# Spreading the first layer norm over the attention steps of the vector engine, and splitting its modulated rows into high and low parts in a separate step

A Trainium2 kernel in raw Bass, reviewed for correctness before it was run.

## The reference

~~~python
import numpy as np
import jax
import jax.numpy as jnp
def _softmax(x, axis=-1):
    return jax.nn.softmax(x, axis=axis)
def _gelu(x):
    return jax.nn.gelu(x, approximate=True)
def _silu(x):
    return jax.nn.silu(x)
def _sigmoid(x):
    return jax.nn.sigmoid(x)
def _layernorm(x, axis=-1, eps=1e-05):
    m = jnp.mean(x, axis=axis, keepdims=True)
    v = jnp.var(x, axis=axis, keepdims=True)
    return (x - m) / jnp.sqrt(v + eps)
def _scatter_add(tgt, idx, src, axis=0):
    return tgt.at[idx].add(src)
def _segment_sum(src, seg, n):
    return jax.ops.segment_sum(src, seg, n)
kernel_name = 'mk_adaln_d1_jaxref_r8_dc5eee'
def setup_inputs(seed: int=0):
    np.random.seed(seed)
    _w = jnp.asarray
    def _L0_attn_setup():
        import jax, jax.numpy as jnp
        import numpy as np
        B, S, H_DIM = (2, 256, 256)
        N_HEADS, D_HEAD = (16, 128)
        key = jax.random.key(seed)
        k1, k2, k3 = jax.random.split(key, 3)
        x = jax.random.normal(k1, (B, S, H_DIM), dtype=jnp.float32)
        w_qkv = jax.random.normal(k2, (H_DIM, 3 * N_HEADS * D_HEAD), dtype=jnp.float32) * 0.02
        w_o = jax.random.normal(k3, (N_HEADS * D_HEAD, H_DIM), dtype=jnp.float32) * 0.02
        return {'x': x, 'w_qkv': w_qkv, 'w_o': w_o}
    _L0_attn_in = _L0_attn_setup()
    def _L0_ffn_setup():
        import jax, jax.numpy as jnp
        import numpy as np
        B, L, D = (2, 128, 256)
        E, K = (8, 2)
        H, HS = (176, 352)
        key = jax.random.key(seed)
        ks = jax.random.split(key, 9)
        s = 0.02
        return {'x': jax.random.normal(ks[0], (B, L, D), dtype=jnp.float32), 'gate_w': jax.random.normal(ks[1], (E, D), dtype=jnp.float32) * s, 'w_gate': jax.random.normal(ks[2], (E, D, H), dtype=jnp.float32) * s, 'w_up': jax.random.normal(ks[3], (E, D, H), dtype=jnp.float32) * s, 'w_down': jax.random.normal(ks[4], (E, H, D), dtype=jnp.float32) * s, 'shgate_w': jax.random.normal(ks[5], (D,), dtype=jnp.float32) * s, 'shw_gate': jax.random.normal(ks[6], (D, HS), dtype=jnp.float32) * s, 'shw_up': jax.random.normal(ks[7], (D, HS), dtype=jnp.float32) * s, 'shw_down': jax.random.normal(ks[8], (HS, D), dtype=jnp.float32) * s}
    _L0_ffn_in = _L0_ffn_setup()
    _L0_c = _w((lambda *s: np.random.randn(*s).astype(np.float32) * 0.05)(8, 256))
    _L0_wmod = _w((lambda *s: np.random.randn(*s).astype(np.float32) * 0.05)(256, 6 * 256) * 256 ** (-0.5))
    _d = {'L0_attn_x': _L0_attn_in['x'], 'L0_attn_w_qkv': _L0_attn_in['w_qkv'], 'L0_attn_w_o': _L0_attn_in['w_o'], 'L0_ffn_gate_w': _L0_ffn_in['gate_w'], 'L0_ffn_w_gate': _L0_ffn_in['w_gate'], 'L0_ffn_w_up': _L0_ffn_in['w_up'], 'L0_ffn_w_down': _L0_ffn_in['w_down'], 'L0_ffn_shgate_w': _L0_ffn_in['shgate_w'], 'L0_ffn_shw_gate': _L0_ffn_in['shw_gate'], 'L0_ffn_shw_up': _L0_ffn_in['shw_up'], 'L0_ffn_shw_down': _L0_ffn_in['shw_down'], 'L0_c': _L0_c, 'L0_wmod': _L0_wmod}
    _x0 = _d['L0_attn_x']
    _d['L0_attn_x'] = jax.random.normal(jax.random.fold_in(jax.random.key(seed), 1), (8, 256, 256), dtype=_x0.dtype)
    del _x0
    return _d
def reference(L0_attn_x, L0_attn_w_qkv, L0_attn_w_o, L0_ffn_gate_w, L0_ffn_w_gate, L0_ffn_w_up, L0_ffn_w_down, L0_ffn_shgate_w, L0_ffn_shw_gate, L0_ffn_shw_up, L0_ffn_shw_down, L0_c, L0_wmod):
    def _L0_attn_ref(x, w_qkv, w_o):
        import jax, jax.numpy as jnp
        import numpy as np
        B, S, H_DIM = (2, 256, 256)
        N_HEADS, D_HEAD = (16, 128)
        b, s, _ = x.shape
        qkv = jnp.einsum('bsh,hf->bsf', x, w_qkv)
        qkv = qkv.reshape(b, s, 3, N_HEADS, D_HEAD)
        q, k, v = (qkv[:, :, 0], qkv[:, :, 1], qkv[:, :, 2])
        q = q.transpose(0, 2, 1, 3)
        k = k.transpose(0, 2, 1, 3)
        v = v.transpose(0, 2, 1, 3)
        scores = jnp.einsum('bhqd,bhkd->bhqk', q, k) / jnp.sqrt(jnp.float32(D_HEAD))
        probs = jax.nn.softmax(scores, axis=-1)
        values = jnp.einsum('bhqk,bhkd->bhkd', probs, v)
        values = values.transpose(0, 2, 1, 3).reshape(b, s, N_HEADS * D_HEAD)
        out = jnp.einsum('bsf,fh->bsh', values, w_o)
        return out
    def _L0_ffn_ref(x, gate_w, w_gate, w_up, w_down, shgate_w, shw_gate, shw_up, shw_down):
        import jax, jax.numpy as jnp
        import numpy as np
        B, L, D = (2, 128, 256)
        E, K = (8, 2)
        H, HS = (176, 352)
        b, l, d = x.shape
        xf = x.reshape(-1, d)
        logits = jnp.einsum('td,ed->te', xf.astype(jnp.float32), gate_w)
        probs = jax.nn.softmax(logits.astype(jnp.float32), axis=-1)
        weights, indices = jax.lax.top_k(probs, K)
        weights = (weights / weights.sum(-1, keepdims=True)).astype(x.dtype)
        onehot = jax.nn.one_hot(indices, E, dtype=x.dtype)
        combine = jnp.einsum('tk,tke->te', weights, onehot)
        g = jnp.einsum('td,edh->teh', xf, w_gate)
        u = jnp.einsum('td,edh->teh', xf, w_up)
        h = jax.nn.silu(g) * u
        out = jnp.einsum('teh,ehd,te->td', h.astype(jnp.float32), w_down.astype(jnp.float32), combine.astype(jnp.float32))
        sgate = jax.nn.sigmoid(xf @ shgate_w)[:, None]
        sh = jax.nn.silu(xf @ shw_gate) * (xf @ shw_up) @ shw_down
        out = out + (sgate * sh).astype(jnp.float32)
        return out.astype(x.dtype).reshape(b, l, d)
    x = L0_attn_x
    mod = (_silu(L0_c) @ L0_wmod).reshape(L0_c.shape[0], 6, 1, -1)
    sa, ca, ga, sb, cb, gb = (mod[:, 0], mod[:, 1], mod[:, 2], mod[:, 3], mod[:, 4], mod[:, 5])
    ga = (2 * (ga >= 0) - 1) * jnp.maximum(jnp.abs(ga), 0.25)
    gb = (2 * (gb >= 0) - 1) * jnp.maximum(jnp.abs(gb), 0.25)
    h = _layernorm(x, axis=-1) * (1 + ca) + sa
    x = x + ga * _L0_attn_ref(h, L0_attn_w_qkv, L0_attn_w_o)
    h = _layernorm(x, axis=-1) * (1 + cb) + sb
    x = x + gb * _L0_ffn_ref(h, L0_ffn_gate_w, L0_ffn_w_gate, L0_ffn_w_up, L0_ffn_w_down, L0_ffn_shgate_w, L0_ffn_shw_gate, L0_ffn_shw_up, L0_ffn_shw_down)
    return x
_drawn_inputs = setup_inputs
def setup_inputs(seed=0):
    import zlib
    import numpy as np
    out = dict(_drawn_inputs(seed))
    spreads = {}
    factors = {'L0_ffn_gate_w': 8.0,
     'L0_ffn_w_gate': 8.0,
     'L0_ffn_w_up': 8.0,
     'L0_ffn_w_down': 8.0,
     'L0_ffn_shgate_w': 8.0,
     'L0_ffn_shw_gate': 8.0,
     'L0_ffn_shw_up': 8.0,
     'L0_ffn_shw_down': 8.0}
    for name, (base, spread) in spreads.items():
        noise = np.random.default_rng([zlib.crc32(name.encode()), seed]).standard_normal(out[name].shape)
        drawn = base * np.exp(spread * noise) if base else spread * noise
        out[name] = jnp.asarray(drawn.astype(out[name].dtype))
    for name, factor in factors.items():
        out[name] = (out[name] * factor).astype(out[name].dtype)
    return out
~~~

## The kernel before

This version passed the check below.

Parts that the change does not touch are left out, as marked.

~~~python
from contextlib import ExitStack
import concourse.bass as bass
from concourse import mybir
P = 128
ALU = mybir.AluOpType
ACT = mybir.ActivationFunctionType
F32 = mybir.dt.float32
I32 = mybir.dt.int32
F32R = mybir.dt.float32r
AX_X = mybir.AxisListType.X
LN_EPS = 1e-5
NEWTON = 3
LN_LINKS = 5 + 3 * NEWTON
GATE_MIN = 0.25
SA, CA, GA, SB, CB, GB = range(6)
def adaln_block(nc, x, w_qkv, w_o, gate_w, w_gate, w_up, w_down, shgate_w, shw_gate, shw_up,
                shw_down, cond, wmod, ident_in, spread_in, order_in, out):
    B, S, D = x.shape
    HD = w_o.shape[0]
    DH = P
    NH = HD // DH
    DC = D // P
    TT = S // P
    E, _, H = w_gate.shape
    HS = shw_gate.shape[1]
    NF = E * H + HS
    FT = -(-NF // P)
    FE = E * H // P
    NT = 512
    TILES = B * S // NT
    TPT = NT // P
    BPT = NT // S
    SCALE = float(DH) ** -0.5
    G = E + 1
    GP = G + G % 2
    UNITS = B * NH
    SLOTS = 4
# ... lines 38 to 40 left out
    with ctx:
        keep, early, late = ctx.enter_context(ExitStack()), ExitStack(), ExitStack()
        top = {}
        def sb(where, name, shape, dt=F32):
# ... lines 45 to 49 left out
            return where.enter_context(nc.sbuf_tensor(name, shape, dt))
# ... lines 51 to 56 left out
        def sem(name):
            return ctx.enter_context(nc.semaphore(name))
# ... lines 59 to 113 left out
        HEAD_BYTES = 3 * D * 4
# ... lines 115 to 149 left out
        def small(n):
            a = off[0]
            off[0] += n
            return late_small[:, a:a + n]
        order = small(TPT * E).rearrange("p (t e) -> p t e", t=TPT)
        lg = small(TPT * GP).rearrange("p (t e) -> p t e", t=TPT)
# ... lines 156 to 163 left out
        stats2 = small(TPT * 6).rearrange("p (t e) -> p t e", t=TPT)
        mv2 = small(TPT * 2).rearrange("p (t e) -> p t e", t=TPT)
        rstd2 = small(TPT)
        rtmp2 = small(TPT)
        assert off[0] <= 1024
        bank = [ctx.enter_context(nc.psum_tensor(f"bank{i}", [P, 512], F32)) for i in range(8)]
        qk_ps = [bank[i][:].rearrange("p (a s) -> p a s", a=2) for i in (0, 1)]
        s_ps = [bank[i][:].rearrange("p (t s) -> p t s", t=TT) for i in (2, 3)]
        v_ps = [bank[i][:].rearrange("p (a s) -> p a s", a=2) for i in (4, 5)]
        acc = bank[6][:].rearrange("p (c s) -> p c s", c=DC)
        tr = bank[7][:].rearrange("p (c s) -> p c s", c=2)
        cst_in = sem("cst_in")
        wmod_in = [sem(f"wmod_in{i}") for i in range(2)]
# ... lines 177 to 181 left out
        mod_ready = sem("mod_ready")
        x_in = sem("x_in")
        xres_in = sem("xres_in")
        w_in = [sem(f"w_in{i}") for i in range(SLOTS)]
        w_hi_done = sem("w_hi_done")
        w_lo_done = sem("w_lo_done")
        ln_chain = sem("ln_chain")
        xn_done = sem("xn_done")
        xn_tr = sem("xn_tr")
        hn_done = sem("hn_done")
        h_hi_done = sem("h_hi_done")
        h_lo_done = sem("h_lo_done")
        qk_made = sem("qk_made")
        qk_hi_done = sem("qk_hi_done")
        qk_lo_done = sem("qk_lo_done")
        v_made = sem("v_made")
        s_made = sem("s_made")
        smax_done = sem("smax_done")
# ... lines 200 to 226 left out
        d_lo_done = sem("d_lo_done")
        ln2_chain = sem("ln2_chain")
        xn2_done = sem("xn2_done")
        xn2_tr = sem("xn2_tr")
        h2_done = sem("h2_done")
        h2_hi_done = sem("h2_hi_done")
        h2_lo_done = sem("h2_lo_done")
        lg_made = sem("lg_made")
        gate_chain = sem("gate_chain")
        gate_sub = sem("gate_sub")
        gate_exp = sem("gate_exp")
        comb_done = sem("comb_done")
        comb_tr = sem("comb_tr")
        combT_done = sem("combT_done")
        g_made = sem("g_made")
        u_made = sem("u_made")
        c_made = sem("c_made")
        silu_done = sem("silu_done")
        fu_done = sem("fu_done")
        fc_done = sem("fc_done")
        f_hi_done = sem("f_hi_done")
        f_lo_done = sem("f_lo_done")
        d_made = sem("d_made")
        y2_done = sem("y2_done")
        y2_tr = sem("y2_tr")
        x2_done = sem("x2_done")
        out_done = sem("out_done")
        def f32(ap):
            return ap.bitcast(F32)
        x_v = x.rearrange("b (t p) d -> b p t d", p=P)
        out_v = out.rearrange("b (t p) d -> p (b t) d", p=P)
        wqkv_v = w_qkv.rearrange("(c p) (a h d) -> h p a c d", p=P, a=3, h=NH)
        wo_v = w_o.rearrange("(h p) n -> h p n", p=P)
        MODS = 6 * DC
        LAG = dict(scores=1, smax=1, exp=2, qsum_p=3, v=4, qsum=5, vals=5, split=6, wo=7)
        STEP_Y = LAG["wo"]
        STEP_LN, STEP_YT, STEP_X1, STEP_XT, STEP_HN = STEP_Y + 1, STEP_Y + 2, STEP_Y + 3, STEP_Y + 4, STEP_Y + 5
        def turn(b, h, lag, stage):
            bb, g = (b, h - lag) if h >= lag else (b - 1, h - lag + NH)
            if not isinstance(b, int) or (0 <= bb < B):
                stage(bb, g, bb * NH + g)
        def wait(eng, s, value):
            if not isinstance(value, int) or value > 0:
                eng.wait_ge(s, value)
        ROWS_STEP, LOGITS_STEP, COMB_STEP, FFN_STEP = 1, 2, 3, 4
        NORM2_STEP = 0
        GROUP_BLOCK, GROUP_BLOCKS = 5, 3
        assert FFN_STEP + GROUP_BLOCK >= STEP_YT and GROUP_BLOCK + GROUP_BLOCKS * (TILES - 1) <= FT
        def group_stages(j, *stages):
            g, k = divmod(j - GROUP_BLOCK, GROUP_BLOCKS)
            if 0 <= g < TILES - 1:
                stages[k](g + 1)
        def rows_parts(t):
            if isinstance(t, int) and t == 0:
                return h2_hi0, h2_lo0
            q = bass.ds(t * NT - NT, NT)
            return h2_hi[:, :, q], h2_lo[:, :, q]
        def rows_bank(g):
            return 5 if g else 0
        block = ctx.enter_context(nc.Block())
        @block.sync
        def _(sp):
            sp.dma_start(ident[:], ident_in).then_inc(cst_in, 16)
            sp.dma_start(c_sb, cond).then_inc(cst_in, 16)
            wmod_v = wmod.rearrange("(c p) n -> p c n", p=P)
            sp.dma_start(wmod_sb[:, :, 0:2 * D], wmod_v[:, :, 0:2 * D]).then_inc(wmod_in[0], 16)
            sp.dma_start(x_ln[:], x_v[0]).then_inc(x_in, 16)
            def head_weights(h):
                if h >= SLOTS:
                    sp.wait_ge(w_lo_done, h - SLOTS + 1)
                slot = wraw[:, h % SLOTS, :]
                dst = slot[:, 0:3 * D].rearrange("p (a c d) -> p a c d", a=3, c=DC)
                for a in range(3):
# ... lines 300 to 304 left out
            sp.dma_start(x_res[:], x_v[0]).then_inc(xres_in, 16)
            for h in range(2, NH):
                head_weights(h)
                if h == SLOTS:
                    sp.wait_ge(xn_done, 1)
                    sp.dma_start(x_ln[:], x_v[1]).then_inc(x_in, 16)
            with sp.Fori(1, B - 1) as b:
                sp.wait_ge(xn_done, b + 1)
                sp.dma_start(x_ln[:], x_v[b + 1]).then_inc(x_in, 16)
                sp.wait_ge(x1_done, b)
                sp.dma_start(x_res[:], x_v[b]).then_inc(xres_in, 16)
            sp.wait_ge(xn_done, B)
            sp.dma_start(x_ln[:], x_v[B - 1]).then_inc(x_in, 16)
            sp.wait_ge(x1_done, B - 1)
            sp.dma_start(x_res[:], x_v[B - 1]).then_inc(xres_in, 16)
            def feature_weights(raw, w, shw):
# ... lines 321 to 323 left out
                sp.dma_start(raw[:, :, E * H:NF], shw.rearrange("(c p) h -> p c h", p=P)).then_inc(fw_in, 16)
            sp.wait_ge(v_made, UNITS - NH + graw_heads)
            feature_weights(graw, w_gate, shw_gate)
            sp.wait_ge(h_lo_done, B + 1)
            sp.dma_start(gw_sb[0:E, :], gate_w).then_inc(small_in, 16)
            sp.dma_start(gw_sb[E:G, :], shgate_w.rearrange("(a d) -> a d", a=1)).then_inc(small_in, 16)
            sp.dma_start(order, order_in.rearrange("p (t e) -> p t e", t=TPT)).then_inc(rank_in, 16)
            sp.wait_ge(v_made, UNITS - NH + uraw_heads)
            feature_weights(uraw, w_up, shw_up)
            sp.wait_ge(v_made, UNITS - NH + draw_heads)
            sp.dma_start(draw[:, 0:FE, :], w_down.rearrange("e h d -> (e h) d").rearrange(
                "(j p) d -> p j d", p=P)).then_inc(dw_in, 16)
# ... lines 336 to 338 left out
            sp.dma_start(draw[0:HS - full * P, FE + full, :], shw_down[full * P:HS, :]).then_inc(dw_in, 16)
            sp.wait_ge(v_made, UNITS)
            sp.dma_start(spread_raw[:], spread_in).then_inc(spread_in_done, 16)
            with sp.Fori(0, TILES) as t:
                sp.wait_ge(x2_done, t + 1)
                sp.dma_start(out_v[:, bass.ds(t * TPT, TPT), :], x2[:]).then_inc(out_done, 16)
            sp.wait_ge(out_done, 16 * TILES)
        @block.tensor
        def _(pe):
            def three(dst, lhs, rhs, start, stop, skip=False):
                n = len(lhs)
                for k in range(n):
                    for m, (i, j) in enumerate(((0, 0), (1, 0), (0, 1))):
                        mm = nc.tensor.matmul(dst, lhs[k][i], rhs[k][j], start=start and k == 0 and m == 0,
                                              stop=stop and k == n - 1 and m == 2, skip_group_check=skip)
                return mm
            pe.wait_ge(cst_in, 32)
            for c in range(DC):
# ... lines 357 to 367 left out
            def x_transposes(b):
                pe.wait_ge(xn_done, b + 1)
                if not isinstance(b, int) or b >= 2:
                    pe.wait_ge(x1_done, b - 1)
                elif b == 1:
                    pe.wait_ge(mod_ready, 1)
                for c in range(DC):
                    for t in range(TT):
                        mm = nc.tensor.transpose(tr[:, c, t * P:(t + 1) * P], xn[:, t, c * P:(c + 1) * P], ident[:])
                mm.then_inc(xn_tr, 1)
            def y_transposes(b):
                pe.wait_ge(y_done, b + 1)
                pe.wait_ge(hn_done, b + 2)
                if isinstance(b, int) and b == B - 1:
                    pe.wait_ge(combT_done, 1)
# ... lines 383 to 386 left out
            def queries_keys(b, g, u):
                if isinstance(b, int) and b == 0:
                    pe.wait_ge(w_lo_done, g + 1)
                if g == 0:
                    pe.wait_ge(h_lo_done, b + 1)
                wait(pe, qk_lo_done, u - 1)
                for a in range(2):
                    mm = three(qk_ps[g % 2][:, a, :],
# ... lines 395 to 400 left out
            def scores(b, g, u):
                r = g % 2
                pe.wait_ge(qk_lo_done, u + 1)
                wait(pe, exp_done, u - 1)
                for t in range(TT):
                    q = slice(t * P, (t + 1) * P)
# ... lines 407 to 409 left out
            def values(b, g, u):
                r = g % 2
                if isinstance(b, int) and u == 0:
                    pe.wait_ge(ones_done, 1)
                wait(pe, vals_done, u - 1)
                three(v_ps[r][:, 0, :], [(wq_hi[:, g, 2, c, :], wq_lo[:, g, 2, c, :]) for c in range(DC)],
                      act_rows(b), True, True)
                pe.wait_ge(psum_lo_done, u + 1)
                nc.tensor.matmul(v_ps[r][:, 1, :], ones[:], psum_hi[:, r, :], start=True, stop=False)
                nc.tensor.matmul(v_ps[r][:, 1, :], ones[:], psum_lo[:, r, :], start=False,
                                 stop=True).then_inc(v_made, 1)
            def project(b, g, u):
                if g == 0:
                    wait(pe, y_done, b)
                pe.wait_ge(o_lo_done, u + 1)
                for c in range(DC):
# ... lines 426 to 440 left out
            for h in range(NH):
                step(0, h)
                if h == 1:
                    pe.wait_ge(hn_done, 1)
                    modulations(1, bank[7], range(2 * DC, MODS))
            with pe.Fori(1, B) as b:
# ... lines 447 to 450 left out
            def gate_weights():
                pe.wait_ge(small_in, 32)
                pe.wait_ge(hn_done, B + 1)
                for c in range(DC):
                    mm = nc.tensor.transpose(bank[7][:, c * GP:c * GP + G], gw_sb[:, c * P:(c + 1) * P],
# ... lines 456 to 567 left out
        def _(act):
# ... lines 569 to 578 left out
            def split_qk(b, g, u):
                act.wait_ge(qk_made, u + 1)
                wait(act, s_made, u - 1)
                copy(qk_hi[:, g % 2], qk_ps[g % 2]).then_inc(qk_hi_done, 1)
            def exponentials(b, g, u):
                r = g % 2
                wait(act, psum_done, u - 1)
                act.wait_ge(nmax_done, u + 1)
                for t in range(TT):
                    e = nc.scalar.activation(probs[:, r, t, :], s_ps[r][:, t, :], ACT.Exp,
                                             bias=nmax[:, r, t:t + 1], scale=SCALE,
                                             accum_out=rsum[:, r, t:t + 1])
                e.then_inc(exp_done, 1)
            def split_psum(b, g, u):
                wait(act, v_made, u - 1)
                act.wait_ge(psum_done, u + 1)
                copy(psum_hi[:, g % 2, :], psum[:, g % 2, :]).then_inc(psum_hi_done, 1)
            def query_sums(b, g, u):
                wait(act, vals_done, u - 1)
                act.wait_ge(v_made, u + 1)
                copy(qsum[:, g % 2, :], v_ps[g % 2][:, 1, :]).then_inc(qsum_done, 1)
            def split_values(b, g, u):
                wait(act, wo_done, u - 1)
                act.wait_ge(vals_done, u + 1)
                copy(o_hi[:, g % 2, :], vals[:, g % 2, :]).then_inc(o_hi_done, 1)
            def step(b, h):
# ... lines 605 to 608 left out
                turn(b, h, LAG["qsum_p"], split_psum)
                if isinstance(b, int) and b == 0 and h + 3 < NH:
                    split_head(h + 3)
            split_head(0)
            split_head(1)
            split_head(2)
            for h in range(NH):
                step(0, h)
            with act.Fori(1, B) as b:
                for h in range(NH):
                    step(b, h)
            def split_down(j):
# ... lines 621 to 641 left out
            def product_hi(i, j, first):
                n = rows_of[j]
                act.wait_ge(fc_done, i + 1)
                if not first or i >= 2:
                    act.wait_ge(d_made, i - 1)
                r = j % 2
                copy(f_hi[0:n, j % 2, :], fu[0:n, r, :]).then_inc(f_hi_done, 1)
            def silu(i, j, first):
                n = rows_of[j]
                act.wait_ge(g_made, i + 1)
                if not first or i:
                    act.wait_ge(fu_done, i)
                nc.scalar.activation(fs[0:n, :], bank[0][0:n, :], ACT.Silu).then_inc(silu_done, 1)
# ... lines 655 to 657 left out
                if k == ROWS_STEP:
                    rows2_hi(0)
                    split_features(0)
                if k == LOGITS_STEP:
                    gates_exp(0)
                    split_features(1)
                if k == COMB_STEP:
                    split_down(0)
                    comb_out(0)
                    act.wait_ge(spread_in_done, 16)
                    copy(spread[:], spread_raw[:]).then_inc(spread_done, 1)
                j = k - FFN_STEP
                if j >= 0:
                    if j:
                        product_hi(j - 1, j - 1, True)
                    silu(j, j, True)
                    if j + 2 < FT:
                        split_features(j + 2)
                    if j + 1 < FT:
                        split_down(j + 1)
                    group_stages(j, rows2_hi, gates_exp, comb_out)
            with act.Fori(1, TILES) as t:
                for j in range(FT):
                    i = t * FT + j
                    product_hi(i - 1, (j - 1) % FT, False)
                    silu(i, j, False)
            product_hi(TILES * FT - 1, FT - 1, False)
        @block.vector
        def _(dve):
            def lo(dst, src, hi):
                return nc.vector.tensor_tensor(dst, src, f32(hi), ALU.subtract)
            chains = {}
            def link(s, ins):
                chains[s.name] = chains.get(s.name, 0) + 1
                ins.then_inc(s, 1)
                dve.wait_ge(s, chains[s.name])
            def counted(s, base):
                n = [0]
                def link(ins):
                    n[0] += 1
                    ins.then_inc(s, 1)
                    dve.wait_ge(s, base + n[0])
                return link
            def deviation(link, v, y, t):
                ts, stt = nc.vector.tensor_scalar, nc.vector.scalar_tensor_tensor
                link(ts(v, v, LN_EPS, None, ALU.add))
                link(ts(t.bitcast(I32), v.bitcast(I32), 1, None, ALU.arith_shift_right))
                link(ts(y.bitcast(I32), t.bitcast(I32), -1.0, float(0x5F3759DF), ALU.mult, ALU.add))
                for _ in range(NEWTON):
                    link(stt(t, y, -0.5, y, ALU.mult, ALU.mult))
                    link(nc.vector.tensor_tensor(t, t, v, ALU.mult))
                    link(stt(y, t, 1.5, y, ALU.add, ALU.mult))
            link(mod_chain, nc.vector.memset(mod[:], 0.0))
            def gate(k, src):
                sgn, mag = mtmp[:, 0], mtmp[:, 1]
                link(mod_chain, nc.vector.tensor_scalar(sgn, src, 0.0, 2.0, ALU.is_ge, ALU.mult))
                link(mod_chain, nc.vector.tensor_scalar(sgn, sgn, -1.0, None, ALU.add))
                link(mod_chain, nc.vector.tensor_tensor(mag, sgn, src, ALU.mult))
                link(mod_chain, nc.vector.tensor_scalar(mag, mag, GATE_MIN, None, ALU.max))
                link(mod_chain, nc.vector.tensor_tensor(mod[:, k, :, 0:B], sgn, mag, ALU.mult))
            def normalise(b):
                link = counted(ln_chain, LN_LINKS * b)
                dve.wait_ge(x_in, 16 * (b + 1))
                for t in range(TT):
                    st = nc.vector.bn_stats(stats[:, t, :], x_ln[:, t, :])
                link(st)
                nc.vector.memset(rtmp[:], 0.0)
                for t in range(TT):
                    st = nc.vector.bn_aggr(mv[:, t, :], stats[:, t, :])
                link(st)
                deviation(link, mv[:, :, 1], rstd[:], rtmp[:])
                if not isinstance(b, int) or b:
                    dve.wait_ge(xn_tr, b)
                for t in range(TT):
                    st = nc.vector.tensor_scalar(xn[:, t, :], x_ln[:, t, :], mv[:, t, 0:1], rstd[:, t:t + 1],
                                                 ALU.subtract, ALU.mult)
                st.then_inc(xn_done, 1)
            def modulate(b):
                dve.wait_ge(xn_tr, b + 1)
                q = bass.ds((b % 2) * S, S)
                for c in range(DC):
                    args = (tr[:, c, :], mod[:, CA, c, bass.ds(b, 1)], mod[:, SA, c, bass.ds(b, 1)])
                    nc.vector.tensor_scalar(h_next[:, c, :], *args, ALU.mult, ALU.add)
                    if c == 0 and (not isinstance(b, int) or b >= 2):
                        dve.wait_ge(v_made, (b - 1) * NH)
                    m = nc.vector.tensor_scalar(h_hi[:, c, q], *args, ALU.mult, ALU.add)
                m.then_inc(hn_done, 1)
                dve.wait_ge(hn_done, b + 1)
                lo(h_lo[:, :, q], h_next[:], h_hi[:, :, q]).then_inc(h_lo_done, 1)
            normalise(0)
            dve.wait_ge(mod_made, 1)
            mps = bank[1][:, 0:MODS * B].rearrange("p (k c b) -> p k c b", k=6, c=DC)
            link(mod_chain, nc.vector.tensor_copy(mod[:, SA, :, 0:B], mps[:, SA]))
            link(mod_chain, nc.vector.tensor_scalar(mod[:, CA, :, 0:B], mps[:, CA], 1.0, None, ALU.add))
            modulate(0)
            nc.vector.tensor_scalar(ones[:], ident[:], 0.0, 1.0, ALU.mult, ALU.add).then_inc(ones_done, 1)
            def split_qk(b, g, u):
                dve.wait_ge(qk_hi_done, u + 1)
                lo(qk_lo[:, g % 2], qk_ps[g % 2], qk_hi[:, g % 2]).then_inc(qk_lo_done, 1)
            def row_max(b, g, u):
                r = g % 2
                dve.wait_ge(s_made, u + 1)
                nc.vector.tensor_reduce(smax[:, r, :], s_ps[r], AX_X, ALU.max).then_inc(smax_done, 1)
                dve.wait_ge(smax_done, u + 1)
                nc.vector.tensor_scalar(nmax[:, r, :], smax[:, r, :], -SCALE, None, ALU.mult).then_inc(nmax_done, 1)
            def row_inverse(b, g, u):
                dve.wait_ge(exp_done, u + 1)
                nc.vector.reciprocal(rinv[:, g % 2, :], rsum[:, g % 2, :]).then_inc(rinv_done, 1)
            def half_sum(b, g, u):
                r = g % 2
                dve.wait_ge(rinv_done, u + 1)
                nc.vector.tensor_scalar(psum_half[:, r, :], probs[:, r, 0, :], rinv[:, r, 0:1], None,
                                        ALU.mult).then_inc(half_done, 1)
            def full_sum(b, g, u):
                r = g % 2
                wait(dve, psum_lo_done, u - 1)
                dve.wait_ge(half_done, u + 1)
                nc.vector.scalar_tensor_tensor(psum[:, r, :], probs[:, r, 1, :], rinv[:, r, 1:2],
                                               psum_half[:, r, :], ALU.mult, ALU.add).then_inc(psum_done, 1)
            def times_v(b, g, u):
                r = g % 2
                wait(dve, o_lo_done, u - 1)
                dve.wait_ge(qsum_done, u + 1)
                nc.vector.tensor_tensor(vals[:, r, :], v_ps[r][:, 0, :], qsum[:, r, :],
                                        ALU.mult).then_inc(vals_done, 1)
            def gated_output(b):
                dve.wait_ge(wo_done, (b + 1) * NH)
                wait(dve, y_tr, b)
                for c in range(DC):
                    m = nc.vector.tensor_scalar(yT[:, c, :], acc[:, c, :], mod[:, GA, c, bass.ds(b, 1)],
                                                None, ALU.mult)
                m.then_inc(y_done, 1)
            def residual1(b):
                dve.wait_ge(y_tr, b + 1)
                dve.wait_ge(xres_in, 16 * (b + 1))
                nc.vector.tensor_tensor(x1[:, bass.ds(TT * b, TT), :], x_res[:], tr, ALU.add).then_inc(x1_done, 1)
            def other_modulations():
                dve.wait_ge(mod_made, 2)
                mps2 = bank[7][:, 0:MODS * B].rearrange("p (k c b) -> p k c b", k=6, c=DC)
                link(mod_chain, nc.vector.tensor_copy(mod[:, SB, :, 0:B], mps2[:, SB]))
                link(mod_chain, nc.vector.tensor_scalar(mod[:, CB, :, 0:B], mps2[:, CB], 1.0, None, ALU.add))
                gate(GA, mps2[:, GA])
                gate(GB, mps2[:, GB])
                nc.vector.memset(mtmp[:, 0, 0, 0:1], 0.0).then_inc(mod_ready, 1)
            def step(b, h):
                last = isinstance(b, int) and b == B
                some = not (isinstance(b, int) and b == 0)
                if some and h == STEP_Y:
                    gated_output(b - 1)
                turn(b, h, LAG["qsum_p"], row_inverse)
                turn(b, h, LAG["vals"], times_v)
                turn(b, h, LAG["qsum_p"], half_sum)
                turn(b, h, LAG["qsum_p"], full_sum)
                turn(b, h, LAG["smax"], row_max)
                turn(b, h, 0, split_qk)
                if not some and h == 2:
                    other_modulations()
                if some and h == STEP_X1:
                    residual1(b - 1)
                if not last and h == STEP_LN:
                    normalise(b + 1)
                if not last and h == STEP_HN:
                    modulate(b + 1)
            for h in range(NH):
                step(0, h)
            with dve.Fori(1, B) as b:
                for h in range(NH):
                    step(b, h)
            def normalise2(g):
                rows = x1[:, g * TPT:(g + 1) * TPT, :]
                dve.wait_ge(x1_done, BPT * (g + 1))
                for t in range(TPT):
                    st = nc.vector.bn_stats(stats2[:, t, :], rows[:, t, :])
                link(ln2_chain, st)
                for t in range(TPT):
                    st = nc.vector.bn_aggr(mv2[:, t, :], stats2[:, t, :])
                link(ln2_chain, st)
                deviation(lambda ins: link(ln2_chain, ins), mv2[:, :, 1], rstd2, rtmp2)
                if g:
                    dve.wait_ge(xn2_tr, g)
                for t in range(TPT):
                    st = nc.vector.tensor_scalar(xn2[:, t, :], rows[:, t, :], mv2[:, t, 0:1],
                                                 rstd2[:, t:t + 1], ALU.subtract, ALU.mult)
                st.then_inc(xn2_done, 1)
            def modulate2(g):
                dve.wait_ge(xn2_tr, g + 1)
                if g:
                    dve.wait_ge(h2_hi_done, g)
                for c in range(DC):
                    for k in range(BPT):
                        b, q = g * BPT + k, slice(k * S, (k + 1) * S)
                        m = nc.vector.tensor_scalar(h2[:, c, q], bank[rows_bank(g) + c][:, q], mod[:, CB, c, b:b + 1],
                                                    mod[:, SB, c, b:b + 1], ALU.mult, ALU.add)
                m.then_inc(h2_done, 1)
                dve.wait_ge(h2_hi_done, g + 1)
                hi, low = rows_parts(g)
                lo(low[:], h2[:], hi[:]).then_inc(h2_lo_done, 1)
            def wide(ap, n=E):
                return ap.unsqueeze(2).to_broadcast([P, TPT, n])
            def expert_weights(g):
                tt, ts, red = nc.vector.tensor_tensor, nc.vector.tensor_scalar, nc.vector.tensor_reduce
                dve.wait_ge(lg_made, g + 1)
                logit = bank[7][:, 0:TPT * GP].rearrange("p (t e) -> p t e", t=TPT)
                link(gate_chain, red(m1, logit[:, :, 0:E], AX_X, ALU.max))
                link(gate_chain, tt(pe_[:, :, 0:E], logit[:, :, 0:E], wide(m1), ALU.subtract))
                ts(pe_[:, :, E:G], logit[:, :, E:G], -1.0, None, ALU.mult).then_inc(gate_sub, 1)
                dve.wait_ge(gate_exp, g + 1)
                link(gate_chain, red(rr, pe_[:, :, 0:E], AX_X, ALU.add))
                link(gate_chain, nc.vector.reciprocal(rr, rr))
                link(gate_chain, tt(pr, pe_[:, :, 0:E], wide(rr), ALU.mult))
                def largest(src, m, sel):
                    link(gate_chain, red(m, src, AX_X, ALU.max))
                    link(gate_chain, tt(sel, src, wide(m), ALU.is_equal))
                    link(gate_chain, tt(sel, sel, order, ALU.mult))
                    link(gate_chain, red(kk, sel, AX_X, ALU.max))
                    link(gate_chain, tt(sel, sel, wide(kk), ALU.is_equal))
                if g == 0:
                    dve.wait_ge(rank_in, 16)
                largest(pr, m1, sel1)
                link(gate_chain, nc.vector.scalar_tensor_tensor(tmp8, sel1, -2.0, pr, ALU.mult, ALU.add))
                largest(tmp8, m2, sel2)
                link(gate_chain, tt(rr, m1, m2, ALU.add))
                link(gate_chain, nc.vector.reciprocal(rr, rr))
                link(gate_chain, tt(sel1, sel1, sel2, ALU.add))
                link(gate_chain, tt(sel1, sel1, pr, ALU.mult))
                link(gate_chain, tt(comb[:, :, 0:E], sel1, wide(rr), ALU.mult))
                link(gate_chain, ts(m1, pe_[:, :, E], 1.0, None, ALU.add))
                link(gate_chain, nc.vector.reciprocal(comb[:, :, E], m1))
                link(gate_chain, nc.vector.tensor_copy(comb_r, comb))
                if g:
                    dve.wait_ge(comb_tr, g)
                nc.vector.tensor_copy(comb2[:, :, 0:G], f32(comb_r))
                link(gate_chain, tt(comb[:, :, :], comb, f32(comb_r), ALU.subtract))
                nc.vector.tensor_copy(comb2[:, :, G:2 * G], comb).then_inc(comb_done, 1)
            def product_lo(i, j):
# ... lines 893 to 896 left out
            def product(i, j, first):
                n = rows_of[j]
                r = j % 2
                if not first or i >= 2:
                    dve.wait_ge(f_lo_done, i - 1)
                dve.wait_ge(silu_done, i + 1)
                dve.wait_ge(u_made, i + 1)
                nc.vector.tensor_tensor(fu[0:n, r, :], fs[0:n, :], bank[1][0:n, :], ALU.mult).then_inc(fu_done, 1)
                dve.wait_ge(fu_done, i + 1)
                dve.wait_ge(c_made, i + 1)
                nc.vector.tensor_tensor(fu[0:n, r, :], fu[0:n, r, :], bank[2][0:n, :], ALU.mult).then_inc(fc_done, 1)
            def scaled_output(t):
                dve.wait_ge(d_made, (t + 1) * FT)
                if not (isinstance(t, int) and t == 0):
                    dve.wait_ge(y2_tr, t)
                for c in range(DC):
                    for k in range(BPT):
                        q = slice(k * S, (k + 1) * S)
                        m = nc.vector.tensor_scalar(y2T[:, c, q], bank[3 + c][:, q],
                                                    mod[:, GB, c, bass.ds(BPT * t + k, 1)], None, ALU.mult)
                m.then_inc(y2_done, 1)
            def residual(t):
                dve.wait_ge(y2_tr, t + 1)
                if not (isinstance(t, int) and t == 0):
                    dve.wait_ge(out_done, 16 * t)
                for k in range(2):
                    src = bank[5 + k][:].rearrange("p (c s) -> p c s", c=2)
                    m = nc.vector.tensor_tensor(x2[:, 2 * k:2 * k + 2, :], x1[:, bass.ds(t * TPT + 2 * k, 2), :],
                                                src, ALU.add)
                m.then_inc(x2_done, 1)
            def gate_weights():
# ... lines 928 to 934 left out
            for k in range(FFN_STEP + FT):
                if k <= STEP_X1:
                    step(B, k)
                if k == NORM2_STEP:
# ... lines 939 to 947 left out
                if j >= 0:
                    if j:
                        product_lo(j - 1, j - 1)
                    product(j, j, True)
                    group_stages(j, modulate2, expert_weights, lambda g: normalise2(g + 1) if g + 1 < TILES else None)
            with dve.Fori(1, TILES) as t:
                for j in range(FT):
# ... lines 955 to 965 left out
        def _(pool):
            def split_head(h):
# ... lines 968 to 971 left out
                nc.gpsimd.tensor_tensor(wo_lo[:, h, :], raw[:, 3 * D:4 * D], f32(wo_hi[:, h, :]),
                                        ALU.subtract).then_inc(w_lo_done, 1)
            def split_psum(b, g, u):
                r = g % 2
                pool.wait_ge(psum_hi_done, u + 1)
                nc.gpsimd.tensor_tensor(psum_lo[:, r, :], psum[:, r, :], f32(psum_hi[:, r, :]),
                                        ALU.subtract).then_inc(psum_lo_done, 1)
            def split_values(b, g, u):
                r = g % 2
                pool.wait_ge(o_hi_done, u + 1)
                nc.gpsimd.tensor_tensor(o_lo[:, r, :], vals[:, r, :], f32(o_hi[:, r, :]),
                                        ALU.subtract).then_inc(o_lo_done, 1)
            def step(b, h):
                turn(b, h, LAG["split"], split_values)
# ... lines 986 to 995 left out
            def split_features(j):
# ... lines 997 to 999 left out
                nc.gpsimd.tensor_tensor(u_lo[:, :, f], uraw[:, :, f], f32(u_hi[:, :, f]),
                                        ALU.subtract).then_inc(gu_lo_done, 1)
            def split_down(j):
                n = rows_of[j]
                pool.wait_ge(d_hi_done, j + 1)
                nc.gpsimd.tensor_tensor(d_lo[0:n, j, :], draw[0:n, j, :], f32(d_hi[0:n, j, :]),
                                        ALU.subtract).then_inc(d_lo_done, 1)
            for k in range(FT + LOGITS_STEP + 1):
                if k < LAG["split"]:
# ... lines 1009 to 1014 left out
_INS = ["L0_attn_x", "L0_attn_w_qkv", "L0_attn_w_o", "L0_ffn_gate_w", "L0_ffn_w_gate", "L0_ffn_w_up",
        "L0_ffn_w_down", "L0_ffn_shgate_w", "L0_ffn_shw_gate", "L0_ffn_shw_up", "L0_ffn_shw_down",
        "L0_c", "L0_wmod"]
def kernel(**inputs):
# ... lines 1019 to 1031 left out
    arrays["order"] = np.tile(ranks, (P, 512 // P))
    nc = bacc.Bacc("TRN2", target_bir_lowering=False, num_devices=1)
    args = [nc.dram_tensor(f"in_{n}", a.shape, mybir.dt.from_np(a.dtype), kind="ExternalInput").ap()
            for n, a in arrays.items()]
    out = nc.dram_tensor("out", arrays["L0_attn_x"].shape, F32, kind="ExternalOutput").ap()
# ... lines 1037 to 1040 left out
~~~

## The change

The first layer norm of the next batch is a chain of fifteen small dependent vector operations, and issuing them back to back leaves the vector engine waiting on its own results. The change cuts `normalise` into numbered stages and issues one after each attention stage of steps 8 to 10, so that other work covers each link's latency. `modulate` now only evacuates the transposed rows from PSUM into `h_next` and frees the bank. A new `split_activations`, one step later, makes the float32r high part and the remainder from SBUF.

~~~diff
--- before.py
+++ after.py
@@ -259,9 +259,10 @@
         wo_v = w_o.rearrange("(h p) n -> h p n", p=P)
         MODS = 6 * DC
         LAG = dict(scores=1, smax=1, exp=2, qsum_p=3, v=4, qsum=5, vals=5, split=6, wo=7)
         STEP_Y = LAG["wo"]
-        STEP_LN, STEP_YT, STEP_X1, STEP_XT, STEP_HN = STEP_Y + 1, STEP_Y + 2, STEP_Y + 3, STEP_Y + 4, STEP_Y + 5
+        STEP_YT, STEP_X1, STEP_XT, STEP_HN = STEP_Y + 2, STEP_Y + 3, STEP_Y + 4, STEP_Y + 5
+        STEP_LN = 8
         def turn(b, h, lag, stage):
             bb, g = (b, h - lag) if h >= lag else (b - 1, h - lag + NH)
             if not isinstance(b, int) or (0 <= bb < B):
                 stage(bb, g, bb * NH + g)
@@ -690,67 +691,74 @@
             def link(s, ins):
                 chains[s.name] = chains.get(s.name, 0) + 1
                 ins.then_inc(s, 1)
                 dve.wait_ge(s, chains[s.name])
-            def counted(s, base):
-                n = [0]
-                def link(ins):
-                    n[0] += 1
-                    ins.then_inc(s, 1)
-                    dve.wait_ge(s, base + n[0])
-                return link
-            def deviation(link, v, y, t):
+            def deviation(n, v, y, t):
                 ts, stt = nc.vector.tensor_scalar, nc.vector.scalar_tensor_tensor
-                link(ts(v, v, LN_EPS, None, ALU.add))
-                link(ts(t.bitcast(I32), v.bitcast(I32), 1, None, ALU.arith_shift_right))
-                link(ts(y.bitcast(I32), t.bitcast(I32), -1.0, float(0x5F3759DF), ALU.mult, ALU.add))
-                for _ in range(NEWTON):
-                    link(stt(t, y, -0.5, y, ALU.mult, ALU.mult))
-                    link(nc.vector.tensor_tensor(t, t, v, ALU.mult))
-                    link(stt(y, t, 1.5, y, ALU.add, ALU.mult))
+                if n == 0:
+                    return ts(v, v, LN_EPS, None, ALU.add)
+                if n == 1:
+                    return ts(t.bitcast(I32), v.bitcast(I32), 1, None, ALU.arith_shift_right)
+                if n == 2:
+                    return ts(y.bitcast(I32), t.bitcast(I32), -1.0, float(0x5F3759DF), ALU.mult, ALU.add)
+                if n % 3 == 0:
+                    return stt(t, y, -0.5, y, ALU.mult, ALU.mult)
+                if n % 3 == 1:
+                    return nc.vector.tensor_tensor(t, t, v, ALU.mult)
+                return stt(y, t, 1.5, y, ALU.add, ALU.mult)
             link(mod_chain, nc.vector.memset(mod[:], 0.0))
             def gate(k, src):
                 sgn, mag = mtmp[:, 0], mtmp[:, 1]
                 link(mod_chain, nc.vector.tensor_scalar(sgn, src, 0.0, 2.0, ALU.is_ge, ALU.mult))
                 link(mod_chain, nc.vector.tensor_scalar(sgn, sgn, -1.0, None, ALU.add))
                 link(mod_chain, nc.vector.tensor_tensor(mag, sgn, src, ALU.mult))
                 link(mod_chain, nc.vector.tensor_scalar(mag, mag, GATE_MIN, None, ALU.max))
                 link(mod_chain, nc.vector.tensor_tensor(mod[:, k, :, 0:B], sgn, mag, ALU.mult))
-            def normalise(b):
-                link = counted(ln_chain, LN_LINKS * b)
-                dve.wait_ge(x_in, 16 * (b + 1))
-                for t in range(TT):
-                    st = nc.vector.bn_stats(stats[:, t, :], x_ln[:, t, :])
-                link(st)
-                nc.vector.memset(rtmp[:], 0.0)
-                for t in range(TT):
-                    st = nc.vector.bn_aggr(mv[:, t, :], stats[:, t, :])
-                link(st)
-                deviation(link, mv[:, :, 1], rstd[:], rtmp[:])
-                if not isinstance(b, int) or b:
-                    dve.wait_ge(xn_tr, b)
-                for t in range(TT):
-                    st = nc.vector.tensor_scalar(xn[:, t, :], x_ln[:, t, :], mv[:, t, 0:1], rstd[:, t:t + 1],
-                                                 ALU.subtract, ALU.mult)
-                st.then_inc(xn_done, 1)
+            def normalise(b, n):
+                if n:
+                    dve.wait_ge(ln_chain, LN_LINKS * b + n)
+                if n == 0:
+                    dve.wait_ge(x_in, 16 * (b + 1))
+                    for t in range(TT):
+                        st = nc.vector.bn_stats(stats[:, t, :], x_ln[:, t, :])
+                    st.then_inc(ln_chain, 1)
+                elif n == 1:
+                    nc.vector.memset(rtmp[:], 0.0)
+                    for t in range(TT):
+                        st = nc.vector.bn_aggr(mv[:, t, :], stats[:, t, :])
+                    st.then_inc(ln_chain, 1)
+                elif n < LN_LINKS:
+                    deviation(n - 2, mv[:, :, 1], rstd[:], rtmp[:]).then_inc(ln_chain, 1)
+                else:
+                    if not isinstance(b, int) or b:
+                        dve.wait_ge(xn_tr, b)
+                    for t in range(TT):
+                        st = nc.vector.tensor_scalar(xn[:, t, :], x_ln[:, t, :], mv[:, t, 0:1],
+                                                     rstd[:, t:t + 1], ALU.subtract, ALU.mult)
+                    st.then_inc(xn_done, 1)
             def modulate(b):
                 dve.wait_ge(xn_tr, b + 1)
+                wait(dve, h_lo_done, b)
+                for c in range(DC):
+                    m = nc.vector.tensor_scalar(h_next[:, c, :], tr[:, c, :], mod[:, CA, c, bass.ds(b, 1)],
+                                                mod[:, SA, c, bass.ds(b, 1)], ALU.mult, ALU.add)
+                m.then_inc(hn_done, 1)
+            def split_activations(b):
                 q = bass.ds((b % 2) * S, S)
-                for c in range(DC):
-                    args = (tr[:, c, :], mod[:, CA, c, bass.ds(b, 1)], mod[:, SA, c, bass.ds(b, 1)])
-                    nc.vector.tensor_scalar(h_next[:, c, :], *args, ALU.mult, ALU.add)
-                    if c == 0 and (not isinstance(b, int) or b >= 2):
-                        dve.wait_ge(v_made, (b - 1) * NH)
-                    m = nc.vector.tensor_scalar(h_hi[:, c, q], *args, ALU.mult, ALU.add)
-                m.then_inc(hn_done, 1)
                 dve.wait_ge(hn_done, b + 1)
+                if not isinstance(b, int) or b >= 2:
+                    dve.wait_ge(v_made, (b - 1) * NH)
+                nc.vector.tensor_scalar(h_hi[:, :, q], h_next[:], 1.0, None, ALU.mult).then_inc(h_hi_done, 1)
+                dve.wait_ge(h_hi_done, b + 1)
                 lo(h_lo[:, :, q], h_next[:], h_hi[:, :, q]).then_inc(h_lo_done, 1)
-            normalise(0)
+            for n in range(LN_LINKS + 1):
+                normalise(0, n)
             dve.wait_ge(mod_made, 1)
             mps = bank[1][:, 0:MODS * B].rearrange("p (k c b) -> p k c b", k=6, c=DC)
             link(mod_chain, nc.vector.tensor_copy(mod[:, SA, :, 0:B], mps[:, SA]))
             link(mod_chain, nc.vector.tensor_scalar(mod[:, CA, :, 0:B], mps[:, CA], 1.0, None, ALU.add))
             modulate(0)
+            split_activations(0)
             nc.vector.tensor_scalar(ones[:], ident[:], 0.0, 1.0, ALU.mult, ALU.add).then_inc(ones_done, 1)
             def split_qk(b, g, u):
                 dve.wait_ge(qk_hi_done, u + 1)
                 lo(qk_lo[:, g % 2], qk_ps[g % 2], qk_hi[:, g % 2]).then_inc(qk_lo_done, 1)
@@ -803,22 +811,33 @@
                 last = isinstance(b, int) and b == B
                 some = not (isinstance(b, int) and b == 0)
                 if some and h == STEP_Y:
                     gated_output(b - 1)
+                def then_normalise(k):
+                    n = (h - STEP_LN) * STAGES + k
+                    if not last and 0 <= n <= LN_LINKS:
+                        normalise(b + 1, n)
                 turn(b, h, LAG["qsum_p"], row_inverse)
+                then_normalise(0)
                 turn(b, h, LAG["vals"], times_v)
+                then_normalise(1)
                 turn(b, h, LAG["qsum_p"], half_sum)
+                then_normalise(2)
                 turn(b, h, LAG["qsum_p"], full_sum)
+                then_normalise(3)
                 turn(b, h, LAG["smax"], row_max)
+                then_normalise(4)
                 turn(b, h, 0, split_qk)
+                then_normalise(5)
                 if not some and h == 2:
                     other_modulations()
                 if some and h == STEP_X1:
                     residual1(b - 1)
-                if not last and h == STEP_LN:
-                    normalise(b + 1)
                 if not last and h == STEP_HN:
                     modulate(b + 1)
+                if not last and h == STEP_HN + 1:
+                    split_activations(b + 1)
+            STAGES = 6
             for h in range(NH):
                 step(0, h)
             with dve.Fori(1, B) as b:
                 for h in range(NH):
@@ -831,9 +850,10 @@
                 link(ln2_chain, st)
                 for t in range(TPT):
                     st = nc.vector.bn_aggr(mv2[:, t, :], stats2[:, t, :])
                 link(ln2_chain, st)
-                deviation(lambda ins: link(ln2_chain, ins), mv2[:, :, 1], rstd2, rtmp2)
+                for n in range(LN_LINKS - 2):
+                    link(ln2_chain, deviation(n, mv2[:, :, 1], rstd2, rtmp2))
                 if g:
                     dve.wait_ge(xn2_tr, g)
                 for t in range(TPT):
                     st = nc.vector.tensor_scalar(xn2[:, t, :], rows[:, t, :], mv2[:, t, 0:1],
~~~

## The check

The check is the build for the chip, then a run in the instruction-level simulator with its race detector on. The run must end, and the outputs must be finite and agree with the reference within bounds. The ways it can end:

A. it passes
B. a data race: two accesses to the same memory (SBUF, PSUM or DRAM) that nothing orders, a PSUM bank conflict among them
C. a semaphore race: a wait that different increments can meet, or an increment or clear that is not ordered with a wait and can change what the wait sees
D. deadlock or hang: instructions wait on each other for ever, whether the build finds the cycle, the simulator stops, or the run times out
E. NaN or inf turns up in an output or on the way
F. wrong values: finite, but they differ from the reference by more than the check allows
G. a read of memory that was never written or still holds another tile's data, or an access out of bounds
H. the build refuses the kernel: no space, an operand or instruction that the hardware rules do not allow, or a check of the builder such as low-precision accumulation
I. the chip stops the program with an error

## The review, before the run

**Stage count.** `LN_LINKS = 5 + 3 * NEWTON` is 14. Stage 0 is `bn_stats`, stage 1 is `memset` plus `bn_aggr`, stages 2 to 13 are `deviation(0..11)`, and stage 14 writes `xn`. In `deviation`, 0, 1 and 2 are the epsilon add, the shift and the magic constant. Then 3, 6, 9 / 4, 7, 10 / 5, 8, 11 fall on `n % 3` equal to 0 / 1 / 2, in the old Newton order. `normalise2` runs `range(LN_LINKS - 2)`, the same 12.

**Placement.** `n = (h - STEP_LN) * STAGES + k` gives 0–5 in step 8, 6–11 in step 9 and 12–14 in step 10 at `k` 0–2. No stage is skipped or repeated. The prologue runs all 15 for batch 0. `STAGES` is assigned before the first call of `step`.

**`ln_chain`.** Stages 0 to 13 each add one, 14 per batch. Stage n waits for `LN_LINKS * b + n`, which is exactly the stages before it. Only the vector engine increments and waits, in program order, so no other increment can meet a wait.

**`stats`, `mv`, `rstd`, `rtmp`.** The interleaved attention stages name none of them. Reuse by the next batch follows the previous batch's `modulate`, whose `xn_tr` wait lies behind `xn_done`. The `memset` of `rtmp` precedes the counted `bn_aggr`, as before.

**`x_ln` and `xn`.** The reload of `x_ln` waits `xn_done`, now raised in step 10, after the last read. Stage 14 waits `xn_tr` for `b` before overwriting `xn`. Tensor needs `xn_done` only at `STEP_XT` 11.

**Deadlock.** Stage 0 waits `x_in` in mid-step 8. That load depends on `xn_done` and `x1_done` from earlier passes; in pass 0 it follows `head_weights(4)`, which needs only `w_lo_done` 1. Stage 14 waits for a transpose of the previous pass. `modulate` in step 12 needs the transposes of step 11, which need `residual1` of step 10. No cycle appears.

**Bank 7 (`tr`).** `modulate` reads both halves and then raises `hn_done`. The new split reads `h_next` and `h_hi`, not `tr`, so `pe.wait_ge(hn_done, b + 2)` in `y_transposes` and the wait before the second modulations still cover `modulate`'s reads.

**`h_next`.** The overwrite has `wait(dve, h_lo_done, b)`, which covers both readers of the previous batch. The split waits `hn_done` for `b + 1` before reading.

**`h_hi`, `h_lo`.** The parity slot of batch b was last used by batch b−2. `dve.wait_ge(v_made, (b - 1) * NH)` covers its 16 heads and now precedes both writes. For batch 8 the value is 112, through batch 6. `lo` waits `h_hi_done` for `b + 1`. Tensor starts a batch on `h_lo_done`, which follows both writes.

**Final counts.** `modulate` and `split_activations` run for batches 0, 1 and 2 to 8: nine increments each, which meet the waits of `B + 1` on `hn_done` and `h_lo_done`. `STEP_HN + 1` is 13, inside the 16 steps of pass 7. The tail has `last` set and issues neither. Late loads over early memory still follow `h_lo_done`, now the last increment of the whole chain.

**Numerics and form.** `h_hi` was the rounded affine result. It is now the rounding of the float32 `h_next` multiplied by 1.0, the same value. Operands are three-dimensional with the same runtime slice that `lo` already used. Output is still float32r, so the matmul operand keeps its rounding producer.

**Least trust.** `h_hi_done` was declared earlier but has no visible use, and parts are omitted. A hidden wait on it would have hung the passing version unless a hidden increment existed. A hidden use of the removed `counted` would stop the build. Neither is suggested by the visible code. Longer-lived register expressions in the loop are a small build risk.

Chances: A 92%, B 2%, C 1%, D 1.5%, E 0.3%, F 1%, G 0.5%, H 1.5%, I 0.2%.

Forecast: A

## The result

The version passed the check.

## Which parts matter

Each of these was run through the same check:

- the change without its part at lines 263 to 263 (from `STEP_LN, STEP_YT, STEP_X1, STEP_XT, STEP_HN = STEP_Y + 1, STEP_Y + 2, `) of the kernel before: passed the check

## Why

**Stage numbering.** `LN_LINKS = 5 + 3 * NEWTON` is 14. The test `0 <= n <= LN_LINKS` therefore admits fifteen stages: six in step 8, six in step 9, and stages 12 to 14 in step 10. With `<` in place of `<=`, stage 14 would never be issued in the steps. `xn_done` would then stop rising, and `x_transposes` would wait for ever at `pe.wait_ge(xn_done, b + 1)` (not run).

**The chain.** Stages 0 to 13 each raise `ln_chain` once, and stage n waits at `dve.wait_ge(ln_chain, LN_LINKS * b + n)`. The base counts 14 per earlier batch and n counts this batch's finished stages, so every dependent operation follows its producer. Asking for `n + 1` would stop the engine at stage 1, which would need 2 while only stage 0 had raised the count (not run). The attention stages in between name none of `stats`, `mv`, `rstd`, `rtmp`, `xn` or `x_ln`.

**Position of the last stage.** Stage 14 is in step 10 and `modulate` is in step 12, where it waits at `dve.wait_ge(xn_tr, b + 1)`. That transpose needs `xn_done`. With `STEP_LN = 11`, stage 14 would fall in step 13. In the vector engine's stream the `xn_tr` wait of step 12 would then stand ahead of the stage whose result that wait needs, so that stage would never be issued and the kernel would hang (not run).

**Loads.** `x_ln` is reloaded only after `xn_done`, which stage 14 raises after the last read of `x_ln`. Nine loads are issued, counting the second load of `x_v[B - 1]`. They meet the wait `16 * (b + 1)` for batches 0 to 8.

**Bank 7.** `modulate` is now the only one of the two functions that reads `tr`. It raises `hn_done` after its last read, and `y_transposes` waits at `pe.wait_ge(hn_done, b + 2)`. Raising that semaphore earlier is safe for bank 7 because `split_activations` reads `h_next` and `h_hi`, and not `tr`.

**The split.** `split_activations` waits for `hn_done`, writes `h_hi`, waits for `h_hi_done`, and only then computes `h_lo`. Tensor starts a batch on `h_lo_done`, after both writes. The prologue calls `split_activations(0)`. Without that call, `pe.wait_ge(h_lo_done, b + 1)` would never pass for batch 0 (not run).

**Buffer reuse.** `wait(dve, h_lo_done, b)` guards `h_next`, and `dve.wait_ge(v_made, (b - 1) * NH)` guards the parity slot of `h_hi` and `h_lo`. Both may repeat an order that already holds through Tensor's program order and the `xn_tr` and `qk_hi_done` waits. No run shows that either is needed.

**What the evidence does not settle.** The run without the part at line 263 decides nothing about timing or order. `STEP_Y` is 7, so the old `STEP_Y + 1` is also 8, and both forms give the same schedule.

The last pass also has a place that the printed lines cannot close. `split_activations(8)` now writes in step 13, while the `graw` load is released by `sp.wait_ge(v_made, UNITS - NH + graw_heads)`. The value of `graw_heads` and the memory under `graw` are in omitted lines, so for that overlap the passing run is the evidence.

## On a chip

The pass shows order and values in the simulator, not that the spread chain is faster. On the Trainium skill's page "VectorE: DVE Perf Modes", eight copies took the same time with a semaphore after each as with one after the last, so the gain has to be measured on a chip. Nothing shown is a chip run of this kernel.

## The review in hindsight

The forecast was right. The deciding steps were the count of stages against `LN_LINKS`, the match of increments to `LN_LINKS * b + n`, and the finding that stage 14 lands in step 10, before the transposes of step 11 and `modulate` in step 12.

One sentence is too broad: "Late loads over early memory still follow `h_lo_done`". In the sync code the first feature load follows `sp.wait_ge(v_made, UNITS - NH + graw_heads)` and stands before `sp.wait_ge(h_lo_done, B + 1)`. Its safety against the later writes of the last pass depends on omitted placement and counts. The review should have listed it as open instead of closed.

The doubt about a hidden use of `h_hi_done` was stated fairly, and the pass removed it. The review also listed the `h_lo_done` and `v_made` waits as protections without asking whether other waits already gave the same order. That does not affect the verdict.

## What to carry to other kernels

When a chain of dependent operations is cut into stages among other work, count that every stage is issued exactly once per trip, and that its wait equals the increments before it. Then place the last stage ahead, in the same engine's stream, of any wait that depends on its result. When one function becomes two, check for each semaphore which accesses it still covers, and check the last trip against loads released by other counts. Before reading anything into a run with a part left out, work out whether leaving it out changes any number.
